# A change to a kernel

A Trainium2 kernel in raw Bass. Each change is traced through the code before it is run; then its result is given, and at the end why.

## The inputs

From the reference program:

~~~python
kernel_name = 'mk_conv_attn_hybrid_d2_conv_nchw256_r2_6672eb'
~~~

The reference program's inputs, by name, type and shape:

~~~text
x: float32 [8, 128, 32, 32]
L0_conv_Wq: float32 [64, 128]
L0_conv_bq: float32 [64]
L0_conv_Wk: float32 [64, 128]
L0_conv_bk: float32 [64]
L0_conv_Wv: float32 [64, 128]
L0_conv_bv: float32 [64]
L0_conv_Wo: float32 [128, 64]
L0_conv_bo: float32 [128]
L1_attn_W_in: float32 [584, 128]
L1_attn_conv_w: float32 [320, 4]
L1_attn_conv_b: float32 [320]
L1_attn_dt_bias: float32 [8]
L1_attn_A_log: float32 [8]
L1_attn_Dp: float32 [8]
L1_attn_gnorm_w: float32 [256]
L1_attn_norm_w: float32 [128]
L1_attn_W_out: float32 [128, 256]
L1_ffn_router_w: float32 [8, 128]
L1_ffn_w1: float32 [8, 128, 128]
L1_ffn_b1: float32 [8, 128]
L1_ffn_w2: float32 [8, 128, 128]
L1_ffn_b2: float32 [8, 128]
~~~

## The kernel

This version passes the check below. Parts that the changes do not touch are left out, as marked.

~~~python
from contextlib import ExitStack
import concourse.bass as bass
from concourse import mybir
ALU = mybir.AluOpType
ACT = mybir.ActivationFunctionType
F32 = mybir.dt.float32
F32R = mybir.dt.float32r
AX_X = mybir.AxisListType.X
AX_XY = mybir.AxisListType.XY
P = 128
# ... lines 11 to 17 stand in the diff
    DV = wv.shape[1]
    NT = N // P
    GN_EPS = 1e-5
    R = N // DV
    QSCALE = DK ** -0.5
    DI = wout.shape[1] * P
    NH = dt_bias.shape[1]
    HD = DI // NH
    DS = 32
    DCONV = conv_w.shape[2]
    LN_EPS = 1e-5
    DVE_FRONT_STEPS = 17
    F32_EPS = 2.0 ** -23
    GN2_EPS = 1e-5
    NE = w1.shape[1]
    EXPERT_STEPS = 15
    with ExitStack() as ctx:
        def sb(name, shape, dt=F32):
            return ctx.enter_context(nc.sbuf_tensor(name, shape, dt))
        def sem(name):
            return ctx.enter_context(nc.semaphore(name))
        ps = ctx.enter_context(nc.psum_tensor("ps", [P, 8, BANK], F32))
        w_qk = sb("w_qk", [P, 2 * DK])
        b_qk = sb("b_qk", [P, 1])
        w_v = sb("w_v", [P, DV])
        b_v = sb("b_v", [P, DV])
        w_o = sb("w_o", [P, P])
        b_o = sb("b_o", [P, 1])
        id_f = sb("id_f", [P, P])
        neg_half = sb("neg_half", [P, 2 * NT])
        neg_one = sb("neg_one", [P, NT])
        X = sb("X", [P, B, N])
        gst = sb("gst", [P, B, 2, 6])
        gmv = sb("gmv", [P, B, 2])
        gE = sb("gE", [P, B, 2])
        gm = sb("gm", [P, B, 2])
        gvar = sb("gvar", [P, B])
        grs = sb("grs", [P, B])
        w_zh = sb("w_zh", [P, DI + NH], F32R)
        w_zl = sb("w_zl", [P, DI + NH], F32R)
        w_xh = sb("w_xh", [P, 3, P], F32R)
        w_xl = sb("w_xl", [P, 3, P], F32R)
        n_w = sb("n_w", [P, 1])
        cw = sb("cw", [P, 3, DCONV])
        cb = sb("cb", [P, 3])
        dtb = sb("dtb", [P, NH])
        a_neg = sb("a_neg", [P, NH])
        dsk = sb("dsk", [P, NH])
        w_out = sb("w_out", [P, 2, P])
# ... lines 67 to 76 stand in the diff
            return A.enter_context(nc.sbuf_tensor(name, shape, dt))
        def msb(name, shape, dt=F32):
            return M.enter_context(nc.sbuf_tensor(name, shape, dt))
        q_a, q_b, k_a, v_st = [asb("q_a0", [P, N], F32R)], [asb("q_b0", [P, N], F32R)], [asb("k_a0", [P, N], F32R)], \
            [asb("v_st0", [P, NT, 2 * DV], F32R)]
        xn = asb("xn", [P, N])
        v_f = asb("v_f", [P, NT, DV])
        q_a.append(asb("q_a1", [P, N], F32R))
        q_b.append(asb("q_b1", [P, N], F32R))
        k_a.append(asb("k_a1", [P, N], F32R))
        v_st.append(asb("v_st1", [P, NT, 2 * DV], F32R))
        probs = asb("probs", [P, 2, N])
        pt_h = asb("pt_h", [P, NT, N], F32R)
        pt_l = asb("pt_l", [P, NT, N], F32R)
        nmax = asb("nmax", [P, NT])
        rsum = [asb(f"rsum{u}", [P, NT]) for u in range(2)]
        rinv = asb("rinv", [P, NT])
        o_t = asb("o_t", [P, N])
# ... lines 95 to 101 stand in the diff
        A.close()
        xc = msb("xc", [P, N])
        xt = msb("xt", [P, NT, P])
        xh = msb("xh", [P, N], F32R)
        xl = msb("xl", [P, N], F32R)
        bst = msb("bst", [P, NT, 6])
        bmv = msb("bmv", [P, NT, 2])
        bve = msb("bve", [P, 2, NT])
        nmean = msb("nmean", [P, NT])
        rs = msb("rs", [P, 2, NT])
        rp1 = msb("rp1", [P, NT])
        rnb = msb("rnb", [P, 2, NT])
        res = [msb("res0", [P, NT, P])]
        cacc = msb("cacc", [P, 3, N])
        xst = msb("xst", [P, 2, N])
        b_t = msb("b_t", [DS, N])
        dtr = msb("dtr", [P, NT, NH])
# ... lines 119 to 127 left out
        zs = [msb(f"zs{u}", [P, 2, N]) for u in range(2)]
        c_t = [msb(f"c_t{u}", [DS, N]) for u in range(2)]
        b_tok = [msb(f"b_tok{u}", [P, NT, DS]) for u in range(2)]
        g_sb = [msb(f"g_sb{u}", [P, NT, P]) for u in range(2)]
# ... lines 132 to 137 left out
        dcy = [msb(f"dcy{u}", [P, NH, P]) for u in range(2)]
        mix = dcy
# ... lines 140 to 146 left out
        sqt = msb("sqt", [P, 2, N])
        sve = msb("sve", [P, NT])
        srs = msb("srs", [P, NT])
        y_t = msb("y_t", [P, 2, N])
        M.close()
        E = ExitStack()
        def esb(name, shape, dt=F32):
            return E.enter_context(nc.sbuf_tensor(name, shape, dt))
# ... lines 155 to 159 left out
        b2_f = esb("b2_f", [NT * NE, N])
# ... lines 161 to 170 left out
        acc, uh, ul = [esb("acc0", [P, NT, P])], [esb("uh0", [P, N], F32R)], [esb("ul0", [P, N], F32R)]
# ... lines 172 to 186 left out
        uh.append(esb("uh1", [P, N], F32R))
        ul.append(esb("ul1", [P, N], F32R))
        hid = [esb(f"hid{u}", [P, BANK]) for u in range(2)]
        o_ch = [esb(f"o_ch{u}", [P, N]) for u in range(2)]
# ... lines 191 to 193 left out
        consts_set = sem("consts_set")
# ... lines 195 to 274 left out
        m_inner_ready = sem("m_inner_ready")
        m_rows_read = sem("m_rows_read")
        m_skip_ready = sem("m_skip_ready")
        m_decay_product = sem("m_decay_product")
        m_decay_ready = sem("m_decay_ready")
        m_mix_ready = sem("m_mix_ready")
# ... lines 281 to 295 left out
        m_carried_skip_ready = sem("m_carried_skip_ready")
        m_gated_ready = sem("m_gated_ready")
        m_squares_summed = sem("m_squares_summed")
        m_dt_copied = sem("m_dt_copied")
        a_exp_ready = sem("a_exp_ready")
        m_softplus_step = sem("m_softplus_step")
        m_factors_ready = sem("m_factors_ready")
        m_wend_ready = sem("m_wend_ready")
        attention_done = sem("attention_done")
        stat_groups = [(0, 1), (1, 2), (2, B)]
        S = [ps[:, 0:2, :], ps[:, 2:4, :]]
        T = ps[:, 4:6, :]
        O = ps[:, 6:8, :]
        lo_banks, hi_banks = ps[:, 0:2, :], ps[:, 2:4, :]
        cum_dram = nc.dram_tensor("cum_dram", (2, 2, NT * NH, P), F32, kind="Internal").ap()
        block = ctx.enter_context(nc.Block())
# ... lines 312 to 318 stand in the diff
            with engine.Fori(0, B // 2 - 1) as i:
                for odd in range(2):
                    body(2 * i + (1 + odd), 1 - odd, False, False)
            body(B - 1, 1, False, True)
        def by_picture(b, banks):
            return O if isinstance(b, int) and b == 0 else banks
        def attended(engine, body):
            body(0, 0, True, False)
            with engine.Fori(0, B // 2 - 1) as i:
                for odd in range(2):
                    body(2 * i + (1 + odd), 1 - odd, False, False)
            body(B - 1, 1, False, True)
        @block.sync
        def _(sp):
            for b in range(B):
                sp.dma_start(X[:, b, :], x[b]).then_inc(picture_loaded, 16)
# ... lines 335 to 340 left out
            sp.dma_start(cst_f[:, 0, :], sel_rows).then_inc(mamba_weights_loaded, 16)
            sp.dma_start(cst_f[:, 1, :], head_rows).then_inc(mamba_weights_loaded, 16)
            def decay_rows(b, u, first, last):
# ... lines 344 to 351 left out
                for part in range(2):
# ... lines 353 to 355 left out
                    r0 = 2 * NT + NH * part
                    sp.dma_start(lhs_c[u][r0:r0 + NH].bitcast(F32), rows).then_inc(m_rows_read, 16)
                sp.wait_ge(m_rows_read, 64 * (b + 1))
                sp.sem_inc(wait_carrier, 1)
            scanned(sp, decay_rows)
            sp.wait_ge(m_inner_ready, B)
            sp.wait_ge(m_x_updated, B - 1)
            sp.sem_inc(out_free, 2)
            for dst, src in expert_loads:
                sp.dma_start(dst[:], src).then_inc(e_weights_loaded, 16)
            with sp.Fori(0, B // 2) as i:
                for u in range(2):
                    b = 2 * i + u
                    sp.wait_ge(e_out_ready, b + 1)
                    sp.dma_start(out[b], o_ch[u][:]).then_inc(out_stored, 16)
                    sp.wait_ge(out_stored, 16 * (b + 1))
# ... lines 372 to 377 stand in the diff
            for n, (b0, b1) in enumerate(stat_groups):
                pool.wait_ge(var_ready, n + 1)
                nc.gpsimd.tensor_tensor(grs[:, b0:b1], gvar[:, b0:b1], neg_half[:, b0:b1],
                                        ALU.pow).then_inc(rstd_ready, 1)
            def heads(t):
                return t.rearrange("p (h d) -> p h d", h=NH)
            def per_head(t):
                return t.rearrange("p (h o) -> p h o", o=1).to_broadcast([t.shape[0], NH, HD])
            def norms(b, u):
                pool.wait_ge(m_var_ready, b + 1)
                nc.gpsimd.tensor_tensor(rs[:], bve[:], neg_half[:, 0:2 * NT].rearrange("p (n t) -> p n t", n=2),
                                        ALU.pow).then_inc(m_rstd_ready, 1)
                pool.wait_ge(m_rstd_ready, b + 1)
                nc.gpsimd.tensor_tensor(rp1[:], rs[:, 0, :], ones_f[:, 0:NT], ALU.add)
                nc.gpsimd.tensor_tensor(rnb[:], rs[:], nmean[:].rearrange("p (o t) -> p o t", o=1).to_broadcast([P, 2, NT]),
                                        ALU.mult).then_inc(m_scales_ready, 1)
            def operands(b, u, c, first):
# ... lines 395 to 397 left out
                nc.gpsimd.tensor_tensor(heads(xw[c % 2][:]), heads(xs[u][:, c, :]), per_head(wend[u][:, c, :]),
                                        ALU.mult).then_inc(m_xw_ready, 1)
                nc.gpsimd.tensor_tensor(heads(xdt[c % 2][:]), heads(xs[u][:, c, :]), per_head(dts[u][:, c, :]),
                                        ALU.mult).then_inc(m_xdt_ready, 1)
                nc.gpsimd.tensor_tensor(heads(xsk[c % 2][:]), heads(xs[u][:, c, :]), per_head(dsk[:, :]),
                                        ALU.mult).then_inc(m_skip_ready, 1)
            def with_skip(b, c):
                pool.wait_ge(m_skip_ready, NT * b + c + 1)
                pool.wait_ge(m_carried_ready, (NT - 1) * b + c)
                nc.gpsimd.tensor_tensor(yo2[c % 2][:], yof[c % 2][:], xsk[c % 2][:],
                                        ALU.add).then_inc(m_carried_skip_ready, 1)
# ... lines 409 to 417 left out
            def scan(b, u, first, last):
                for c in range(NT):
# ... lines 420 to 423 left out
                    if c < NT - 2:
                        pool.wait_ge(m_state_ready, (NT - 1) * b + c + 1)
                        nc.gpsimd.tensor_tensor(heads(sdec[:]), heads(state[(c + 1) % 2][:]),
                                                per_head(eo[u][0:DS, 2, NH * (c + 1):NH * (c + 2)]),
                                                ALU.mult).then_inc(m_state_decayed, 1)
# ... lines 429 to 439 left out
            def norm(b, u):
# ... lines 441 to 443 left out
                nc.gpsimd.tensor_tensor(enb[:], ers[:], emv[:, :, 0], ALU.mult).then_inc(e_shift_ready, 1)
                pool.wait_ge(e_shift_ready, 2 * b + 1)
                nc.gpsimd.tensor_tensor(enb[:], enb[:], neg_one[:], ALU.mult).then_inc(e_shift_ready, 1)
# ... lines 447 to 462 left out
        def _(pe):
            def group_means(n):
                b0, b1 = stat_groups[n]
                pe.wait_ge(moments_ready, n + 1)
                nc.tensor.matmul(ps[:, 7, 2 * b0:2 * b1], gmean[:], gE[:, b0:b1, :].rearrange("p b s -> p (b s)"),
                                 start=True, stop=True).then_inc(groups_ready, 1)
            def scores(b, u, j, start=False):
                if not (start and j < 2):
                    pe.wait_ge(probs_ready, NT * b + j - 1)
                for h in range(2):
                    o = S[j % 2][:, h, :]
                    kk = k_a[u][:, h * BANK:(h + 1) * BANK]
# ... lines 475 to 477 left out
            def projections(b):
# ... lines 479 to 481 left out
                for h in range(2):
                    last = nc.tensor.matmul(O[:, h, :], w_qk[:], xn[:, h * BANK:(h + 1) * BANK], start=True, stop=True)
# ... lines 484 to 490 left out
            def turn(b, j, start):
                pe.wait_ge(probs_ready, NT * b + j + 1)
                for h in range(2):
                    if not (start and j == 0):
                        pe.wait_ge(probs_low_ready, 2 * (NT * b + j - 1) + h + 1)
                    for k in range(4):
                        last = nc.tensor.transpose(T[:, h, k * P:(k + 1) * P],
                                                   probs[:, j % 2, (4 * h + k) * P:(4 * h + k + 1) * P], id_f[:])
                    last.then_inc(probs_turned, 1)
            def pv(b, u, h, quarter):
# ... lines 501 to 504 left out
                for k in range(2 * quarter, 2 * quarter + 2):
                    for part in (pt_h, pt_l):
                        last = nc.tensor.matmul(O[:, h, :], v_st[u][:, k, :], part[:, k, h * BANK:(h + 1) * BANK],
# ... lines 508 to 563 left out
            def cols(banks, t, w):
                q = BANK // w
# ... lines 566 to 570 left out
            def group(b, u, g, h):
# ... lines 572 to 578 left out
                r = slice(h * BANK, (h + 1) * BANK)
                last = split((hi_banks, lo_banks, hi_banks)[g][:, h, :], (w_xh[:, g, :], w_xl[:, g, :]),
# ... lines 581 to 583 left out
            def turn_in(b):
# ... lines 585 to 587 left out
                for t in range(NT):
                    last = nc.tensor.transpose(cols(by_picture(b, lo_banks), t, P), xc[:, t * P:(t + 1) * P], id_f[:])
                last.then_inc(m_tokens_turned, 1)
            def turn_normed(b, u):
# ... lines 592 to 594 left out
                else:
                    pe.wait_ge(m_inner_ready, b)
                if not isinstance(b, int) or b > 1:
                    pe.wait_ge(m_x_updated, b - 1)
                for t in range(NT):
                    last = nc.tensor.transpose(cols(by_picture(b, hi_banks), t, P), xt[:, t, :], id_f[:])
# ... lines 601 to 608 left out
            def gates(b, u, g, h):
# ... lines 610 to 615 left out
                r = slice(h * BANK, (h + 1) * BANK)
                c = slice(g * P, (g + 1) * P)
                last = split((lo_banks, hi_banks)[g][:, h, :], (w_zh[:, c], w_zl[:, c]), (xh[:, r], xl[:, r]))
                if h == 1:
                    last.then_inc(m_z_product, 1)
            def turn_x(b, u, g):
                pe.wait_ge(m_silu_ready, 3 * b + g + 1)
                pe.wait_ge(m_z_ready, 2 * b + g + 1)
                for t in range(NT):
                    last = nc.tensor.transpose(cols((lo_banks, hi_banks)[g], t, P), xst[:, g, t * P:(t + 1) * P], id_f[:])
                last.then_inc(m_x_turned, 1)
            def cumulate(b, u):
                pe.wait_ge(m_dt_ready, b + 1)
                pe.wait_ge(m_conv_ready, 3 * b + 2)
                nc.tensor.matmul(lo_banks[:, 0, 0:64], tri_f[:], dec_a[:], start=True, stop=True)
                nc.tensor.matmul(lo_banks[:, 0, 64:128], ones_f[:], dec_a[:], start=True, stop=True)
                nc.tensor.matmul(lo_banks[0:64, 1, 0:P], dec_a[:], tri_f[:], start=True,
                                 stop=True).then_inc(m_cumulated, 1)
            def turn_b(b, u):
                pe.wait_ge(m_silu_ready, 3 * b + 3)
                pe.wait_ge(m_x_gathered, 3 * b + 1)
                pe.sem_inc(wait_carrier, 1)
                for t in range(NT):
                    last = nc.tensor.transpose(lo_banks[:, 0, t * DS:(t + 1) * DS], b_t[:, t * P:(t + 1) * P],
                                               id_f[0:DS, 0:DS])
                last.then_inc(m_x_turned, 1)
            def inner_products(b, u):
                pe.wait_ge(m_x_gathered, 3 * b + 2)
                for t in range(NT):
                    r = slice(t * P, (t + 1) * P)
                    last = nc.tensor.matmul(cols(hi_banks, t, P), b_t[:, r], c_t[u][:, r], start=True, stop=True)
                last.then_inc(m_inner_product, 1)
            def decay(b, u, c, first=False):
                if c == 0:
                    pe.wait_ge(m_rows_read, 64 * (b + 1))
# ... lines 651 to 661 stand in the diff
                if c == 0:
                    pe.wait_ge(m_x_gathered, 3 * b + 3)
                    if not first:
                        pe.wait_ge(m_carried_ready, (NT - 1) * b)
                else:
                    pe.wait_ge(m_state_ready, (NT - 1) * b + c)
                    if c >= 2:
                        pe.wait_ge(m_carried_ready, (NT - 1) * b + c - 1)
                nc.tensor.matmul(ps[0:DS, 7, 0:DI], b_tok[u][:, c, :], xw[c % 2][:], start=True,
                                 stop=True).then_inc(m_state_product, 1)
            def sum_of_squares(b, c):
                pe.wait_ge(m_square_ready, NT * b + c + 1)
                for g in range(2):
                    last = nc.tensor.matmul(ps[:, 6, DI + c:DI + c + 1], sqt[:, g, c * P:(c + 1) * P], ones_f[:, 0:1],
                                            start=(g == 0), stop=(g == 1))
                if c == NT - 1:
                    last.then_inc(m_squares_summed, 1)
            def out_product(b):
                pe.wait_ge(m_gated_ready, NT * b + NT)
                if not isinstance(b, int) or b < B - 1:
                    pe.wait_ge(m_inner_ready, b + 2)
                for c in range(NT):
                    for g in range(2):
                        last = nc.tensor.matmul(cols(hi_banks, c, P), y_t[:, g, c * P:(c + 1) * P], w_out[:, g, :],
                                                start=(g == 0), stop=(g == 1))
                last.then_inc(m_out_product, 1)
            def scan(b, u, first, last):
                for c in range(NT):
# ... lines 690 to 700 left out
                    if c >= 1:
# ... lines 702 to 704 left out
                        nc.tensor.matmul(ps[:, 7, DI:2 * DI], c_t[u][:, c * P:(c + 1) * P], state[c % 2][:],
                                         start=True, stop=True).then_inc(m_carried_product, 1)
                    if not last:
                        pieces(b + 1, 1 - u, c - 0.25)
                    if c + 1 < NT:
                        decay(b, u, c + 1)
                    if not last:
                        pieces(b + 1, 1 - u, c)
                    if c >= 1 or not first:
                        pe.wait_ge(m_gated_ready, NT * b + c)
                    if c == 0 and not first:
                        pe.wait_ge(m_square_mean_ready, b)
                    if c >= 2:
                        sum_of_squares(b, c - 2)
                    pe.wait_ge(m_mix_ready, NT * b + c + 1)
                    pe.wait_ge(m_xdt_ready, NT * b + c + 1)
                    for g in range(2):
                        for q in range(4):
# ... lines 723 to 738 stand in the diff
                    elif c == 3:
                        pe.wait_ge(m_x_gathered, 3 * B)
                        turn_tokens(0)
                    elif c == 4:
                        pe.wait_ge(e_weights_split, 1)
                        pe.wait_ge(m_x_updated, B - 1)
                        logits(0, 0)
                    elif c == 6:
                        turn_weights(0, 0)
                    elif c == 7:
                        second_biases(0)
            pe_parts = [(turn_normed, (), 1.5), (group, (0, 0), 3), (group, (0, 1), 3), (steps, (), 3),
                        (group, (1, 0), 3.5), (group, (1, 1), 3.5), (group, (2, 0), 4.5),
                        (group, (2, 1), 4.5), (cumulate, (), 5), (gates, (0, 0), 6), (gates, (0, 1), 6),
                        (gates, (1, 0), 6), (gates, (1, 1), 6), (turn_x, (0,), 6), (turn_x, (1,), 6),
                        (turn_b, (), 6.75), (inner_products, (), 7.5)]
            def pieces(b, u, slot):
                for part, of, at in pe_parts:
                    if at == slot:
                        part(b, u, *of)
            Y_BANKS = [(3, 6, 7)[n % 3] for n in range(2 * NE - 1)] + [6]
            def expert(b, u, n):
# ... lines 761 to 764 left out
                r = slice(h * BANK, (h + 1) * BANK)
                split(ps[:, 4 + n % 2, :], (w1_h[:, e, :], w1_l[:, e, :]),
                      (uh[u][:, r], ul[u][:, r])).then_inc(e_hidden_product, 1)
            def second(b, n, first):
# ... lines 769 to 775 left out
                for t in range(4):
                    last = nc.tensor.matmul(ps[:, Y_BANKS[n], t * P:(t + 1) * P], hid[n % 2][:, t * P:(t + 1) * P],
                                            w2_f[:, e, :], start=True, stop=True)
                last.then_inc(e_second_product, 1)
            def turn_tokens(b):
# ... lines 781 to 785 left out
                for t in range(NT):
                    last = nc.tensor.transpose(cols(lo_banks, t, P), un[:, t, :], id_f[:])
                last.then_inc(e_turned, 1)
            def logits(b, u):
# ... lines 790 to 792 left out
                for t in range(NT):
                    r = slice(t * P, (t + 1) * P)
                    last = split(ps[:, 2, t * NE:(t + 1) * NE], (uh[u][:, r], ul[u][:, r]), (rw_h[:], rw_l[:]))
                last.then_inc(e_logits, 1)
            def turn_weights(b, u):
                pe.wait_ge(e_gates_ready, b + 1)
                pe.sem_inc(wait_carrier, 1)
                nc.tensor.transpose(ps[0:NT * NE, 2, P:2 * P], comb[u][:].rearrange("p t e -> p (t e)"),
                                    id_f[:]).then_inc(e_gates_turned, 1)
            def second_biases(b):
                pe.wait_ge(e_gates_copied, b + 1)
                for h in range(2):
                    last = nc.tensor.matmul(lo_banks[:, h, :], comb_t[:], b2_f[:, h * BANK:(h + 1) * BANK],
                                            start=True, stop=True)
                last.then_inc(e_bias_product, 1)
            def turn_out(b, u):
# ... lines 809 to 811 left out
                for t in range(NT):
                    done = nc.tensor.transpose(cols(lo_banks, t, P), acc[u][:, t, :], id_f[:])
                done.then_inc(e_sum_turned, 1)
# ... lines 815 to 863 left out
        def _(act):
# ... lines 865 to 935 left out
            def high(b, u):
                act.wait_ge(m_normed_turned, b + 1)
                nc.scalar.activation(two(xh[:]), by_picture(b, hi_banks), ACT.Copy).then_inc(m_xh_ready, 1)
            def tap(b, u, g):
                banks = (hi_banks, lo_banks, hi_banks)[g]
# ... lines 941 to 947 left out
            def silus(b, u):
                for g in range(2):
                    act.wait_ge(m_z_product, 3 * b + 2 + g)
                    nc.scalar.activation(two(zs[u][:, g, :]), (lo_banks, hi_banks)[g], ACT.Silu).then_inc(m_z_ready, 1)
# ... lines 952 to 963 left out
            def gather_x(b, u):
                for g in range(2):
                    act.wait_ge(m_x_turned, 3 * b + g + 1)
                    nc.scalar.activation(xs[u][:, :, g * P:(g + 1) * P].rearrange("p (a t) c -> p a t c", a=2),
                                         (lo_banks, hi_banks)[g].rearrange("p a (t c) -> p a t c", c=P),
# ... lines 969 to 980 left out
            def decays(b, c, first):
# ... lines 982 to 984 left out
                nc.scalar.activation(dcy[c % 2][:].rearrange("p (a h) t -> p a (h t)", a=2), ps[:, 4:6, :],
                                     ACT.Exp).then_inc(m_decay_ready, 1)
            def scan(b, u, first, last):
                for c in range(NT):
                    if c == 0:
                        if not last:
                            pieces(b + 1, 1 - u, c)
# ... lines 992 to 994 left out
                    if not last:
                        pieces(b + 1, 1 - u, c - 0.25)
# ... lines 997 to 1000 left out
                    if c >= 1 and not last:
                        pieces(b + 1, 1 - u, c)
                    if c >= 1:
                        square(b, c - 1)
                    if not last:
                        pieces(b + 1, 1 - u, c + 0.5)
# ... lines 1007 to 1016 left out
            def pieces(b, u, slot):
                for part, of, at in act_parts:
                    if at == slot:
                        part(b, u, *of)
# ... lines 1021 to 1035 left out
            def gelu(b, n):
# ... lines 1037 to 1039 left out
                nc.scalar.activation(hid[n % 2][:], ps[:, 4 + n % 2, :], ACT.Gelu,
# ... lines 1041 to 1078 left out
        def _(dve):
            def statistics(b):
                dve.wait_ge(picture_loaded, 16 * (b + 1))
                for h in range(2):
                    last = nc.vector.bn_stats(gst[:, b, h, :], X[:, b, h * BANK:(h + 1) * BANK])
# ... lines 1084 to 1091 left out
            def moments(n):
                b = slice(*stat_groups[n])
                nc.vector.tensor_copy(gE[:, b, 0], gmv[:, b, 0])
                link(nc.vector.tensor_tensor(gE[:, b, 1], gmv[:, b, 0], gmv[:, b, 0], ALU.mult))
                nc.vector.tensor_tensor(gE[:, b, 1], gE[:, b, 1], gmv[:, b, 1], ALU.add).then_inc(moments_ready, 1)
            def variances(n):
                b = slice(*stat_groups[n])
                dve.wait_ge(groups_ready, n + 1)
                means = ps[:, 7, 2 * b.start:2 * b.stop].rearrange("p (b s) -> p b s", s=2)
                link(nc.vector.tensor_copy(gm[:, b, :], means))
                link(nc.vector.tensor_tensor(gvar[:, b], gm[:, b, 0], gm[:, b, 0], ALU.mult))
                link(nc.vector.tensor_tensor(gvar[:, b], gm[:, b, 1], gvar[:, b], ALU.subtract))
                nc.vector.tensor_scalar(gvar[:, b], gvar[:, b], 0.0, GN_EPS, ALU.max, ALU.add).then_inc(var_ready, 1)
            def prepare_mamba():
                dve.wait_ge(mamba_weights_loaded, 16 * (len(loads) - 9 + 2))
                link(nc.vector.tensor_scalar(w_z[:], w_z[:], n_w[:, 0:1], None, ALU.mult))
                link(nc.vector.tensor_scalar(w_x[:], w_x[:], n_w[:, 0:1], None, ALU.mult))
                for g in range(2):
# ... lines 1110 to 1120 stand in the diff
                dve.wait_ge(a_exp_ready, 1)
                link(nc.vector.tensor_scalar(a_neg[:], a_neg[:], -1.0, None, ALU.mult))
            def normalize(b, n):
                dve.wait_ge(rstd_ready, n + 1)
                nc.vector.tensor_scalar(xn[:], X[:, b, :], gm[:, b, 0:1], grs[:, bass.ds(b, 1)],
                                        ALU.subtract, ALU.mult).then_inc(xn_ready, 1)
            def q_and_k(b, u):
                dve.wait_ge(qk_high_ready, 3 * b + 3)
                tq = O[0:DK].rearrange("p a (c r) -> p (a c) r", r=R)
                qh = q_a[u][0:DK].bitcast(F32).rearrange("p (r c) -> p c r", r=R)
                for dst, r0 in ((q_b[u], 0), (q_a[u], DK)):
                    nc.vector.scalar_tensor_tensor(dst[r0:r0 + DK].rearrange("p (r c) -> p c r", r=R), tq,
                                                   b_qk[0:DK, 0:1], qh, ALU.add, ALU.subtract).then_inc(qk_low_ready, 1)
                nc.vector.scalar_tensor_tensor(k_a[u][DK:2 * DK].rearrange("p (a n) -> p a n", a=2), O[DK:2 * DK],
                                               b_qk[DK:2 * DK, 0:1],
                                               k_a[u][0:DK].bitcast(F32).rearrange("p (a n) -> p a n", a=2),
                                               ALU.add, ALU.subtract).then_inc(qk_low_ready, 1)
            def v_parts(b, u):
                dve.wait_ge(v_product, b + 1)
                v_bias = b_v[:].rearrange("p (o v) -> p o v", o=1).to_broadcast([P, NT, DV])
# ... lines 1141 to 1155 left out
            def divide(b, u):
# ... lines 1157 to 1160 left out
                nc.vector.tensor_tensor(o_n[:], O[:, 0, :].rearrange("p (k v) -> p k v", v=DV),
                                        rinv[:].rearrange("p (k o) -> p k o", o=1).to_broadcast([P, NT, DV]),
                                        ALU.mult).then_inc(o_normed, 1)
# ... lines 1164 to 1218 left out
            def per_head(t, d=HD):
                return t.rearrange("p (h o) -> p h o", o=1).to_broadcast([t.shape[0], NH, d])
            def tile(t, banks=lo_banks):
                return banks[:, t // 4, (t % 4) * P:(t % 4 + 1) * P]
            def front(b, u):
# ... lines 1224 to 1230 left out
                def statistics():
# ... lines 1232 to 1239 left out
                    nc.vector.tensor_scalar(nmean[:], bmv[:, :, 0], -1.0, None, ALU.mult)
                    step(nc.vector.tensor_scalar(bve[:, 0, :], bmv[:, :, 1], LN_EPS, None, ALU.add))
                    nc.vector.scalar_tensor_tensor(bve[:, 1, :], bve[:, 0, :], F32_EPS, bmv[:, :, 1],
                                                   ALU.mult, ALU.add).then_inc(m_var_ready, 1)
                def low():
                    dve.wait_ge(m_xh_ready, b + 1)
                    nc.vector.tensor_tensor(two(xl[:]), by_picture(b, hi_banks), two(xh[:].bitcast(F32)),
                                            ALU.subtract).then_inc(m_xl_ready, 1)
                def conv(g, k):
                    rows = P if g < 2 else 2 * DS
                    banks = (hi_banks, lo_banks, hi_banks)[g][0:rows].rearrange("p a n -> p (a n)")
                    if k == 1:
                        dve.wait_ge(m_tap_ready, 3 * b + g + 1)
                    ins = nc.vector.scalar_tensor_tensor(cacc[0:rows, g, k:N], banks[:, 0:N - k],
                                                         cw[0:rows, g, DCONV - 1 - k:DCONV - k],
                                                         cacc[0:rows, g, k:N], ALU.mult, ALU.add)
# ... lines 1256 to 1259 left out
                def steps():
                    dve.wait_ge(m_dt_copied, b + 1)
                    step(nc.vector.tensor_tensor(dtr[:], dtr[:],
                                                 dtb[:].rearrange("p (o h) -> p o h", o=1).to_broadcast([P, NT, NH]),
                                                 ALU.add))
                    nc.vector.scalar_tensor_tensor(dta[:], xf, -1.0, xf, ALU.mult,
                                                   ALU.max).then_inc(m_exponent_ready, 1)
                def softplus(half):
# ... lines 1268 to 1273 left out
                    else:
                        step(nc.vector.tensor_tensor(dtc[:], dtc[:], dti[:], ALU.mult))
                        step(nc.vector.tensor_tensor(dtl[:], dtl[:], dtc[:], ALU.add))
                        step(nc.vector.scalar_tensor_tensor(df, xf, 0.0, dtl[:], ALU.max, ALU.add))
                        nc.vector.tensor_tensor(dec_a[:].rearrange("p (c h) -> p c h", h=NH), dts[u][:],
                                                a_neg[:].rearrange("p (o h) -> p o h", o=1).to_broadcast([P, NT, NH]),
                                                ALU.mult).then_inc(m_dt_ready, 1)
                def exponents():
                    dve.wait_ge(m_cumulated, b + 1)
                    nc.vector.tensor_copy(ein[:, 2, :], ps[:, 0, 64:128])
                    if not isinstance(b, int) or b > 0:
                        dve.wait_ge(m_rows_read, 64 * b)
                    nc.vector.tensor_copy(ein[:, 0, :], ps[:, 0, 0:64])
                    step(nc.vector.tensor_copy(cth[:], ps[0:64, 1, 0:P]))
                    nc.vector.tensor_tensor(ctl[:], ps[0:64, 1, 0:P], cth[:].bitcast(F32),
                                            ALU.subtract).then_inc(m_rows_ready, 1)
                    nc.vector.tensor_tensor(ein[:, 1, :], ps[:, 0, 64:128], ein[:, 0, :],
                                            ALU.subtract).then_inc(m_exponent_ready, 1)
                def ends():
                    dve.wait_ge(m_factors_ready, b + 1)
                    nc.vector.tensor_tensor(wend[u][:].rearrange("p c h -> p (c h)"), eo[u][:, 1, :], df,
                                            ALU.mult).then_inc(m_wend_ready, 1)
# ... lines 1296 to 1303 stand in the diff
                        (conv, (1, 3), 4), (softplus, (0,), 4.5), (softplus, (1,), 4.5),
                        (exponents, (), 4.5), (conv, (2, 1), 5), (conv, (2, 2), 5), (conv, (2, 3), 5),
# ... lines 1306 to 1314 stand in the diff
                                        ALU.add).then_inc(m_square_mean_ready, 1)
            def output(b, u):
                dve.wait_ge(m_rms_ready, b + 1)
                dve.wait_ge(m_out_product, b + 1)
                for c in range(NT):
                    last = nc.vector.scalar_tensor_tensor(X[:, b, c * P:(c + 1) * P], tile(c, hi_banks),
                                                          srs[:, c:c + 1], res[u][:, c, :], ALU.mult, ALU.add)
                last.then_inc(m_x_updated, 1)
            def run_at(parts, slot):
                for part, of, at in parts:
                    if at == slot:
                        part(*of)
            def scan(b, u, first, last):
                if not last:
                    parts = front(b + 1, 1 - u)
                else:
# ... lines 1331 to 1334 left out
                for c in range(NT):
# ... lines 1336 to 1339 left out
                    if c < NT - 1:
# ... lines 1341 to 1343 left out
                        if c == 0:
                            nc.vector.tensor_copy(state[1][:], ps[0:DS, 7, 0:DI]).then_inc(m_state_ready, 1)
                        else:
                            dve.wait_ge(m_state_decayed, (NT - 2) * b + c)
                            nc.vector.tensor_tensor(state[(c + 1) % 2][:], ps[0:DS, 7, 0:DI], sdec[:],
                                                    ALU.add).then_inc(m_state_ready, 1)
                    if c >= 1:
                        dve.wait_ge(m_carried_product, (NT - 1) * b + c)
                        if c >= 3 or not first:
                            dve.wait_ge(m_carried_skip_ready, (NT - 1) * b + c - 2)
                        nc.vector.tensor_tensor(heads(yof[c % 2][:]), heads(ps[:, 7, DI:2 * DI]),
                                                per_head(eo[u][:, 0, NH * c:NH * c + NH]), ALU.mult).then_inc(m_carried_ready, 1)
# ... lines 1356 to 1366 left out
                    nc.vector.tensor_tensor(y_t[:, :, r], ps[:, 6, 0:DI].rearrange("p (g t) -> p g t", g=2),
                                            zs[u][:, :, r], ALU.mult).then_inc(m_gated_ready, 1)
# ... lines 1369 to 1379 left out
            def by_tile(t, n):
                return t.rearrange("p (t o) -> p t o", o=1).to_broadcast([P, NT, n])
            def scores(b, u):
                n = [0]
                io = iota[:].rearrange("p (o e) -> p o e", o=1).to_broadcast([P, NT, NE])
# ... lines 1385 to 1401 left out
                def largest():
                    dve.wait_ge(e_logits, b + 1)
                    step(nc.vector.tensor_copy(lg[:].rearrange("p t e -> p (t e)"), ps[:, 2, 0:NT * NE]))
# ... lines 1405 to 1408 left out
                    nc.vector.tensor_tensor(tsh[:], top[:], top[:, :, 0:1].to_broadcast([P, NT, 8]),
                                            ALU.subtract).then_inc(e_top_ready, 1)
                def places():
# ... lines 1412 to 1415 left out
                    nc.vector.tensor_tensor(oh1[:], io, tif[:, :, 0:1].to_broadcast([P, NT, NE]), ALU.is_equal)
                    step(nc.vector.tensor_tensor(oh2[:], io, tif[:, :, 1:2].to_broadcast([P, NT, NE]), ALU.is_equal))
                def softmax():
# ... lines 1419 to 1421 left out
                    step(nc.vector.tensor_tensor(tp[:], tex[:, :, 0:2], by_tile(trc[:], 2), ALU.mult))
# ... lines 1423 to 1425 left out
                def weights():
                    step(nc.vector.tensor_tensor(tp[:], tp[:], by_tile(tw[:], 2), ALU.mult))
                    nc.vector.tensor_tensor(oh1[:], oh1[:], tp[:, :, 0:1].to_broadcast([P, NT, NE]), ALU.mult)
                    step(nc.vector.tensor_tensor(oh2[:], oh2[:], tp[:, :, 1:2].to_broadcast([P, NT, NE]), ALU.mult))
                    nc.vector.tensor_tensor(comb[u][:], oh1[:], oh2[:], ALU.add).then_inc(e_gates_ready, 1)
                def turned():
                    dve.wait_ge(e_gates_turned, b + 1)
                    nc.vector.tensor_copy(comb_t[:], ps[0:NT * NE, 2, P:2 * P]).then_inc(e_gates_copied, 1)
# ... lines 1434 to 1440 left out
            def experts(b, u, first, last):
# ... lines 1442 to 1444 left out
                for k in range(2 * NE):
# ... lines 1446 to 1450 left out
                    for t in range(4):
                        tt = 4 * h + t
                        done = nc.vector.scalar_tensor_tensor(acc[u][:, tt, :], ps[:, bank, t * P:(t + 1) * P],
                                                              comb[u][:, tt, e:e + 1], acc[u][:, tt, :],
                                                              ALU.mult, ALU.add)
                    done.then_inc(e_added, 1)
# ... lines 1457 to 1460 left out
            nc.vector.tensor_scalar(w_qk[:, 0:DK], w_qk[:, 0:DK], QSCALE, None, ALU.mult)
            link(nc.vector.tensor_scalar(b_qk[0:DK, :], b_qk[0:DK, :], QSCALE, None, ALU.mult))
            link(statistics(0))
            moments(0)
            variances(0)
            normalize(0, 0)
            q_and_k(0, 0)
            v_parts(0, 0)
            maximum(0, 0)
            maximum(0, 1)
            attended(dve, attend)
            divide(B - 1, 1)
            residual(B - 1)
            dve.sem_inc(attention_done, 1)
            for part, of, _ in first_parts[2:]:
                part(*of)
            scanned(dve, scan)
            mean_square(B - 1)
            output(B - 1, 1)
# ... lines 1480 to 1486 stand in the diff
    import concourse.bacc as bacc
    from concourse.bass_utils import run_bass_kernel_spmd as run
    g = {k: np.asarray(v) for k, v in inputs.items()}
    a = {
        "x": g["x"].reshape(8, 128, 1024),
        "wqk": np.concatenate([g["L0_conv_Wq"].T, g["L0_conv_Wk"].T], 1),
        "bqk": np.concatenate([g["L0_conv_bq"], g["L0_conv_bk"]])[:, None],
        "wv": g["L0_conv_Wv"].T,
        "bv_rows": np.broadcast_to(g["L0_conv_bv"], (128, 64)),
        "wo2": np.concatenate([g["L0_conv_Wo"].T] * 2, 0),
        "bo": g["L0_conv_bo"][:, None],
        "ident": np.eye(128, dtype=np.float32),
        "fold": np.tile(np.eye(64, dtype=np.float32), (2, 1)),
        "group_mean": np.kron(np.eye(32), np.full((4, 4), 0.25)).astype(np.float32),
    }
    w_in, cwt, cbs = g["L1_attn_W_in"], g["L1_attn_conv_w"], g["L1_attn_conv_b"]
    xbc = w_in[256:576]
    order = np.concatenate([np.arange(256), np.tile(np.arange(256, 320), 2)])
    rows = np.arange(32)
    sel = (rows[:, None, None] % 8 == np.arange(8)[None, :, None]) & (rows[:, None, None] < 16)
    head = -1.0 * ((rows[:, None, None] % 8 == np.arange(8)[None, :, None]) & (rows[:, None, None] >= 16))
    full = np.ones((32, 8, 128), np.float32)
    b2_blocks = np.zeros((8, 8, 8, 128), np.float32)
    for t in range(8):
        b2_blocks[t, :, t] = g["L1_ffn_b2"]
    b2_blocks = b2_blocks.reshape(64, 1024)
    a |= {
        "wz": np.concatenate([w_in[:256], w_in[576:]]).T,
        "wx": xbc[order].T.reshape(128, 3, 128),
        "norm_w": g["L1_attn_norm_w"][:, None],
        "conv_w": cwt[order].reshape(3, 128, 4).transpose(1, 0, 2),
        "conv_b": cbs[order].reshape(3, 128).T,
        "dt_bias": np.broadcast_to(g["L1_attn_dt_bias"], (128, 8)),
        "a_log": np.broadcast_to(g["L1_attn_A_log"], (128, 8)),
        "d_skip": np.broadcast_to(g["L1_attn_Dp"], (128, 8)),
        "wout": g["L1_attn_W_out"].T.reshape(2, 128, 128).transpose(1, 0, 2),
# ... lines 1523 to 1529 stand in the diff
        "w1": g["L1_ffn_w1"].transpose(1, 0, 2),
        "b1": g["L1_ffn_b1"].T,
        "w2": g["L1_ffn_w2"].transpose(1, 0, 2),
        "b2_blocks": b2_blocks,
        "iota8": np.broadcast_to(np.arange(8, dtype=np.float32), (128, 8)),
    }
    nc = bacc.Bacc("TRN2", target_bir_lowering=False, num_devices=1)
    arrays, args = {}, []
    for name in _INS:
        v = np.ascontiguousarray(a[name])
        arrays[f"in_{name}"] = v
        args.append(nc.dram_tensor(f"in_{name}", v.shape, mybir.dt.from_np(v.dtype), kind="ExternalInput").ap())
    out = nc.dram_tensor("out_0", (8, 128, 1024), F32, kind="ExternalOutput").ap()
    hybrid_kernel(nc, *args, out)
    r = run(nc, [arrays], core_ids=[0])
    return r.results[0]["out_0"].reshape(8, 128, 32, 32)
~~~

## The check

Each version is built for the chip and then run in the instruction-level simulator with its race detector on. The run must end, and the outputs must be finite and agree with the reference within bounds. A version can fail by a data race, a semaphore race, a deadlock, NaN or inf, wrong values, a read of memory that it has not written, or a refusal by the build. The simulator fills memory that was never written with NaN and refuses most reads of bytes that still belong to an earlier tile.

## Change 1, to the kernel above

~~~diff
--- before.py
+++ after.py
@@ -11,7 +11,7 @@
 BANK = 512
 def hybrid_kernel(nc, x, wqk, bqk, wv, bv_rows, wo2, bo, ident, fold, group_mean,
                   wz, wx, norm_w, conv_w, conv_b, dt_bias, a_log, d_skip, wout, gnorm_w,
-                  tri, ones, neg_mask, sel_rows, head_rows,
+                  tri, ones, sel_rows, head_rows,
                   router, w1, b1, w2, b2_blocks, iota8, out):
     B, C, N = x.shape
     DK = bqk.shape[0] // 2
@@ -67,10 +67,8 @@
         g_w = sb("g_w", [P, 2])
         tri_f = sb("tri_f", [P, P])
         ones_f = sb("ones_f", [P, P])
-        mask_r = sb("mask_r", [P, BANK], F32R)
-        id_r = sb("id_r", [P, P], F32R)
-        lhs_c = [sb(f"lhs_c{u}", [32, NT, P], F32R) for u in range(2)]
-        rhs_c = [sb(f"rhs_c{u}", [32, NH, P], F32R) for u in range(2)]
+        lhs_c = [sb(f"lhs_c{u}", [P, NT, P], F32R) for u in range(2)]
+        rhs_c = [sb(f"rhs_c{u}", [P, NH, P], F32R) for u in range(2)]
         A = ExitStack()
         M = ExitStack()
         def asb(name, shape, dt=F32):
@@ -95,7 +93,6 @@
         o_n = asb("o_n", [P, NT, DV])
         w_z = asb("w_z", [P, DI + NH])
         w_x = asb("w_x", [P, 3, P])
-        mask_f = asb("mask_f", [P, BANK])
         cst_f = asb("cst_f", [32, 2, N])
         fold_f = asb("fold_f", [P, DV])
         gmean = asb("gmean", [P, P])
@@ -312,7 +309,7 @@
         loads = [(w_qk, wqk), (b_qk, bqk), (w_v, wv), (b_v, bv_rows), (w_o, wo2), (b_o, bo),
                  (id_f, ident), (fold_f, fold), (gmean, group_mean), (w_z, wz), (w_x, wx), (n_w, norm_w),
                  (cw, conv_w), (cb, conv_b), (dtb, dt_bias), (a_neg, a_log), (dsk, d_skip), (w_out, wout),
-                 (g_w, gnorm_w), (tri_f, tri), (ones_f, ones), (mask_f, neg_mask)]
+                 (g_w, gnorm_w), (tri_f, tri), (ones_f, ones)]
         expert_loads = [(w1_f, w1), (w2_f, w2), (b1_f, b1), (b2_f, b2_blocks), (rw_f, router), (iota, iota8)]
         def scanned(engine, body):
             body(0, 0, True, False)
@@ -372,6 +369,9 @@
                     sp.sem_inc(out_free, 1)
         @block.gpsimd
         def _(pool):
+            for u in range(2):
+                nc.gpsimd.memset(lhs_c[u][:].bitcast(F32), 0.0)
+                nc.gpsimd.memset(rhs_c[u][:].bitcast(F32), 0.0)
             nc.gpsimd.memset(neg_one[:], -1.0)
             nc.gpsimd.memset(neg_half[:], -0.5).then_inc(consts_set, 1)
             pool.wait_ge(consts_set, 1)
@@ -651,11 +651,9 @@
                 if not (first and c == 0):
                     pe.wait_ge(m_decay_ready, NT * b + c)
                 for h in range(2):
-                    o = ps[:, 4 + h, :]
-                    nc.tensor.matmul(o, id_r[:], mask_r[:], start=True, stop=False)
-                    done = nc.tensor.matmul(o, lhs_c[u][:, c, :],
+                    done = nc.tensor.matmul(ps[:, 4 + h, :], lhs_c[u][:, c, :],
                                             rhs_c[u][:, 4 * h:4 * h + 4, :].rearrange("p h t -> p (h t)"),
-                                            start=False, stop=True)
+                                            start=True, stop=True)
                 done.then_inc(m_decay_product, 1)
             def state_product(b, u, c, first):
                 pe.wait_ge(m_xw_ready, NT * b + c + 1)
@@ -723,16 +721,16 @@
                             h = 4 * g + q
                             nc.tensor.matmul(ps[q * HD:(q + 1) * HD, 6, g * P:(g + 1) * P],
                                              xdt[c % 2][:, h * HD:(h + 1) * HD], mix[c % 2][:, h, :],
-                                             start=True, stop=False, tile_position=(0, q * HD))
-                        if g == 0 and not last:
-                            pieces(b + 1, 1 - u, c + 0.25)
-                        if c == 0:
-                            pe.wait_ge(m_skip_ready, NT * b + 1)
-                        else:
-                            pe.wait_ge(m_carried_skip_ready, (NT - 1) * b + c)
+                                             start=(g == 0), stop=False, tile_position=(0, q * HD),
+                                             skip_group_check=True)
+                    if c == 0:
+                        pe.wait_ge(m_skip_ready, NT * b + 1)
+                    else:
+                        pe.wait_ge(m_carried_skip_ready, (NT - 1) * b + c)
+                    for g in range(2):
                         done = nc.tensor.matmul(ps[:, 6, g * P:(g + 1) * P],
                                                 (xsk[0] if c == 0 else yo2[c % 2])[:, g * P:(g + 1) * P], id_f[:],
-                                                start=False, stop=True)
+                                                start=False, stop=True, skip_group_check=True)
                     done.then_inc(m_y_product, 1)
                     if not last:
                         pieces(b + 1, 1 - u, c + 0.5)
@@ -1110,11 +1108,10 @@
                     nc.vector.tensor_scalar(w_out[:, g, :], w_out[:, g, :], g_w[:, g:g + 1], None, ALU.mult)
                 nc.vector.tensor_copy(w_zh[:], w_z[:])
                 nc.vector.tensor_copy(w_xh[:], w_x[:])
-                nc.vector.tensor_copy(mask_r[:], mask_f[:])
-                nc.vector.tensor_copy(id_r[:], id_f[:])
+                dve.wait_ge(consts_set, 1)
                 for u in range(2):
-                    nc.vector.tensor_copy(lhs_c[u][:].rearrange("p c t -> p (c t)"), cst_f[:, 0, :])
-                    done = nc.vector.tensor_copy(rhs_c[u][:].rearrange("p c t -> p (c t)"), cst_f[:, 1, :])
+                    nc.vector.tensor_copy(lhs_c[u][0:32].rearrange("p c t -> p (c t)"), cst_f[:, 0, :])
+                    done = nc.vector.tensor_copy(rhs_c[u][0:32].rearrange("p c t -> p (c t)"), cst_f[:, 1, :])
                 link(done)
                 nc.vector.tensor_tensor(w_zl[:], w_z[:], w_zh[:].bitcast(F32), ALU.subtract)
                 link(nc.vector.tensor_tensor(w_xl[:], w_x[:], w_xh[:].bitcast(F32), ALU.subtract))
@@ -1296,8 +1293,9 @@
                 def inner():
                     assert n[0] == DVE_FRONT_STEPS, n
                     dve.wait_ge(m_inner_product, b + 1)
-                    nc.vector.tensor_copy(g_sb[u][:].rearrange("p (a t) s -> p a (t s)", a=2),
-                                          hi_banks).then_inc(m_inner_ready, 1)
+                    nc.vector.tensor_tensor(g_sb[u][:], hi_banks.rearrange("p a (t s) -> p (a t) s", s=P),
+                                            tri_f[:].rearrange("p (o s) -> p o s", o=1).to_broadcast([P, NT, P]),
+                                            ALU.mult).then_inc(m_inner_ready, 1)
                     dve.wait_ge(m_inner_ready, b + 1)
                 return [(statistics, (), -0.25), (low, (), 2), (conv, (0, 1), 3.5), (conv, (0, 2), 3.5),
                         (conv, (0, 3), 3.5), (steps, (), 3.5), (conv, (1, 1), 4), (conv, (1, 2), 4),
@@ -1306,9 +1304,9 @@
                         (ends, (), 7), (inner, (), 7.5)]
             def mixed(b, u, c):
                 dve.wait_ge(m_decay_ready, NT * b + c + 1)
-                nc.vector.tensor_tensor(mix[c % 2][:], dcy[c % 2][:],
-                                        g_sb[u][:, c:c + 1,
-                                                :].to_broadcast([P, NH, P]), ALU.mult).then_inc(m_mix_ready, 1)
+                nc.vector.scalar_tensor_tensor(mix[c % 2][:], dcy[c % 2][:], 1.0,
+                                               g_sb[u][:, c:c + 1, :].to_broadcast([P, NH, P]),
+                                               ALU.min, ALU.mult).then_inc(m_mix_ready, 1)
             def mean_square(b):
                 dve.wait_ge(m_squares_summed, b + 1)
                 nc.vector.tensor_scalar(sve[:], ps[:, 6, DI:DI + NT], 1.0 / DI, GN2_EPS, ALU.mult,
@@ -1480,7 +1478,7 @@
             scanned(dve, experts)
 _INS = ['x', 'wqk', 'bqk', 'wv', 'bv_rows', 'wo2', 'bo', 'ident', 'fold', 'group_mean',
         'wz', 'wx', 'norm_w', 'conv_w', 'conv_b', 'dt_bias', 'a_log', 'd_skip', 'wout', 'gnorm_w',
-        'tri', 'ones', 'neg_mask', 'sel_rows', 'head_rows',
+        'tri', 'ones', 'sel_rows', 'head_rows',
         'router', 'w1', 'b1', 'w2', 'b2_blocks', 'iota8']
 def kernel(**inputs):
     import numpy as np
@@ -1523,7 +1521,6 @@
         "gnorm_w": g["L1_attn_gnorm_w"].reshape(2, 128).T,
         "tri": np.triu(np.ones((128, 128), np.float32)),
         "ones": np.ones((128, 128), np.float32),
-        "neg_mask": np.tile(np.tril(np.full((128, 128), -1e30, np.float32), -1), (1, 4)),
         "sel_rows": (sel * full).astype(np.float32).reshape(32, 1024),
         "head_rows": (head * full).astype(np.float32).reshape(32, 1024),
         "router": g["L1_ffn_router_w"].T,
~~~

### Trace

1. The hunks in order.
   - The `neg_mask` parameter goes.
   - `mask_r` and `id_r` go. `lhs_c`/`rhs_c` grow from 32 to P partitions.
   - `mask_f` goes.
   - `loads` loses `(mask_f, neg_mask)`.
   - Pool gets four memsets over `lhs_c`/`rhs_c` before the `consts_set` increment.
   - The decay matmul on banks 4 and 5 loses its mask matmul and starts its own group.
   - The bank 6 product uses `start=(g == 0)`, drops the `c + 0.25` pieces, and moves the skip waits and skip matmuls after both `g`.
   - `prepare_mamba` drops two copies, waits on `consts_set`, and copies into `[0:32]`.
   - `inner` multiplies by `tri_f`.
   - `mixed` becomes min with 1.0, then a product.
   - `_INS` and the host array lose `neg_mask`.

2. Parameters. `hybrid_kernel` and `_INS` both lose `neg_mask` between `ones` and `sel_rows`, so positions still match. `mask_r`, `id_r` and `mask_f` have no printed reader left.

3. Space. `lhs_c` costs NT*P*4 = 4096 bytes per partition whether it has 32 or 128 partitions, because a smaller tensor reserves its bytes on all partitions anyway. Three tensors leave, so the total shrinks.

4. Load count. `loads` now has 9 + 12 = 21 entries. The DVE wait is `16 * (len(loads) - 9 + 2)` = 16*14 = 224: twelve Mamba loads plus the two `cst_f` loads. It was 240 with thirteen. The loop that issues them is in lines 335-340, left out; the formula follows the length.

5. Who writes partitions 32 to 127 of `lhs_c` and `rhs_c` before PE reads them? Pool: `nc.gpsimd.memset(lhs_c[u][:].bitcast(F32), 0.0)` and its twin, for u = 0 and 1. The increment sits on the fifth instruction after them, the `neg_half` memset. Does its completion cover the earlier four? The Trainium skill's GPSIMD page says each core takes the next instruction only after its own share of the last, and an instruction completes when all eight cores are done with their writes landed. All four memsets have therefore finished when `consts_set` is 1.

6. Does the memset race with the constant copies in rows 0 to 31? DVE has `dve.wait_ge(consts_set, 1)` directly before the loop, so the copies follow. Pool waits on nothing before that increment, so no cycle forms.

7. DMA into the rows: `r0 = 2 * NT + NH * part` gives 16 and 24, thus `lhs_c` rows 16 to 31. The DMA's waits and the `rhs_c` part are in left-out lines. DVE increments `m_rows_ready` in `exponents`, well after `prepare_mamba`. PE waits `m_rows_read` at 64*(b+1), that is 64 for b = 0 and 512 for b = 7, and that chain passes through DVE's `consts_set` wait if the DMA waits on `m_rows_ready`. Rows 32 to 127 hold zero in both operands and add 0*0 to the contraction.

8. Decay group. Each half writes a whole 512-column bank, 4 or 5, with `start=True, stop=True`, so nothing stale remains. The wait on `m_decay_ready` before the loop stays.

9. Bank 6. HD = 256/8 = 32, so q selects quadrant q. At g = 0, four matmuls with start clear the bits of bank 6 in quadrants 0 to 3 and write columns 0 to 127. At g = 1, columns 128 to 255 are written without start. Would they add onto the last chunk? The PSUM page of the Trainium skill says a start clears the whole 2 KiB bank on the quadrants written, and a later matmul overwrites where the bit is clear. Each quadrant's g = 0 start precedes its g = 1 write, and MATMULs run in program order, so g = 1 overwrites. Then the skip matmul over 128 partitions finds set bits in both column ranges and adds.

10. Does anything intervene to clear bits? `sum_of_squares(b, c - 2)` starts in bank 6 at column 256 + c - 2, but it runs before the g loop and finishes its own two-matmul group. The removed `pieces(..., c + 0.25)` matched slots ending in .25; `pe_parts` has 1.5, 3, 3.5, 4.5, 5, 6, 6.75 and 7.5. None is lost. The sums already stored in columns 256 onward keep their data, since only bits are cleared.

11. Waits around it. At c = 0 the skip waits for `m_skip_ready` at NT*b + 1; at c = 7 it waits for `m_carried_skip_ready` at 7*b + 7. Both now come once before both skip matmuls, earlier than the operands are read. Bank 6 reuse is still held by `m_gated_ready` at NT*b + c. The g = 1 head products need only `mix` and `xdt`, already waited for.

12. `inner`. `hi_banks` is [128, 2, 512]; the strides 512 and 4*128 merge, giving [128, 8, 128]. `g_sb` and the broadcast `tri_f` have the same shape. One input is PSUM and one is SBUF, which VectorE may take. `tri_f` lies among the loads waited for in step 4.

13. Orientation. `b_t` is stationary, so partitions are source tokens s and columns are target tokens t. `np.triu` keeps s <= t. The old `tril(..., -1)` killed s > t. The two agree.

14. `mixed` computes min(dcy, 1) times g in place, with one tensor scalar and three-dimensional operands. For s <= t the exponent is a sum of non-positive steps, so min changes only rounding excess. For s > t the exponent is positive; min bounds it by 1, and the masked g gives 0.

15. Can the exponential overflow for s > t? The exponent is up to the sum of dt*|A| over 127 tokens. Beyond about 88 fp32 gives inf in `dcy`. min(inf, 1) is 1, and 1*0 is 0, so the product stays finite. Whether inputs reach 88 depends on `A_log` and `dt_bias`, which are not printed; a check for inf in intermediates would then object. This remains open. The exponent is a finite difference of rounded parts, so no NaN arises.

16. Forecast. Ordering, bits, shapes and mask orientation close. The riskiest new access is PE's read of rows 32 to 127, closed by `dve.wait_ge(consts_set, 1)` after Pool's memsets. The remaining doubt is an overflowed `dcy`, which `ALU.min` contains before any product. A pass is more likely, with inf on the way as the main alternative.

Verdict before the run: it passes the check (chance of passing: 70 in 100).

### Result

The version produced NaN or inf.

~~~text
NonfiniteError: dt.float32@ps_set+2048:[[4096, 128], [1, 1024]]_acted has 3052 nonfinite elements, 2.3284912109375%
~~~

## Trying a fix

Step 15 left this fault open: offset 2048 is 4*512, so the message names `ps[:, 4:6, :]`, and 3052 of 128*1024 results of `ACT.Exp` are infinite. Deleting the mask matmul exposes it. The exponent needs bounding before `ACT.Exp`; `ALU.min` in `mixed` comes after the message.

~~~diff
--- before.py
+++ after.py
@@ -275,4 +275,5 @@
         m_decay_product = sem("m_decay_product")
         m_decay_ready = sem("m_decay_ready")
+        m_decay_clamped = sem("m_decay_clamped")
         m_mix_ready = sem("m_mix_ready")
         m_xdt_ready = sem("m_xdt_ready")
@@ -981,6 +982,8 @@
                 if c >= 2 or not first:
                     act.wait_ge(m_y_product, NT * b + c - 1)
-                nc.scalar.activation(dcy[c % 2][:].rearrange("p (a h) t -> p a (h t)", a=2), ps[:, 4:6, :],
-                                     ACT.Exp).then_inc(m_decay_ready, 1)
+                d = dcy[c % 2][:].rearrange("p (a h) t -> p a (h t)", a=2)
+                nc.scalar.activation(d, ps[:, 4:6, :], ACT.Relu, scale=-1.0).then_inc(m_decay_clamped, 1)
+                act.wait_ge(m_decay_clamped, NT * b + c + 1)
+                nc.scalar.activation(d, d, ACT.Exp, scale=-1.0).then_inc(m_decay_ready, 1)
             def scan(b, u, first, last):
                 for c in range(NT):
~~~

`ACT.Relu` with scale -1 turns x into max(-x, 0), and `ACT.Exp` with scale -1 then sees min(x, 0), so no result overflows and causal exponents keep their values. `m_decay_clamped` orders the two ScalarE instructions; `m_decay_ready` still rises once per chunk. The left-out waits likely guard both accesses. New risks are the in-place activation, one more semaphore, and a later fault in bank 6 that the overflow hid. A pass is likelier. Chance of passing: 77 in 100.

The patched version passed the check.

The run confirms the bound placed before `ACT.Exp`; the patched version was not run on a chip. The patch cures the overflow and keeps the mask matmul out, at the price of a second ScalarE pass per chunk and one more semaphore. "causal exponents keep their values" holds only at or below 0: a rounding excess above 0 becomes 0, which leaves `ALU.min` in `mixed` almost nothing to trim. Of the waits that `decays` had before the patch, the patch prints only the one on `m_y_product`; the try took the other from left-out lines.

## Why change 1 failed

The message counts nonfinite results of an activation, not of an output, so such a result fails the check even if later instructions make it harmless. Before the change, `nc.tensor.matmul(o, id_r[:], mask_r[:], ...)` put -1e30 on every s > t, so that Exp gave 0 there.

By the code, min(inf, 1) times 0 is finite, so the final values need not be wrong; this was not run on a chip.

The trace in hindsight. Step 15 found the place and left it open: "Whether inputs reach 88 depends on `A_log` and `dt_bias`, which are not printed; ... This remains open." The wrong weighing is in step 16, which expected a pass because `ALU.min` "contains" the overflow "before any product", although step 15 had itself named a check on intermediates.

The printed code pointed the other way. The removed mask was what bounded the Exp input for s > t, and the sum runs over up to 127 tokens, so an average step of dt*|A| of about 0.7 is enough (88/127 is 0.69). The size of the inputs was not printed, so the count could not be known, but the inf deserved the first rank.

Step 14's min and mask argument is sound for the final values only. The patched version bounds the exponent itself at 0, before `ACT.Exp`, and keeps the min at 1 after it. Steps 9 and 13, on the bits of bank 6 and the orientation of the mask, hold. Two details did not decide the run but are wrong: in step 5 the increment sits on the second instruction after the four memsets, not the fifth, and in step 14 the scalar is the immediate 1.0, not a tensor.

To carry over. Where a change moves a mask from before an exponential to after it, and the masked inputs can overflow the exponential, bound its input there: a zero product alone turns inf into NaN, and a min before that product keeps the result finite but does not stop a check on intermediates.
